# A change to a kernel

A Trainium2 kernel in raw Bass. Each change is traced through the code before it is run; then its result is given, and at the end why.

## The kernel

This version passes the check below. Parts that the changes do not touch are left out, as marked.

~~~python
import numpy as np
import concourse.bass as bass
from concourse import mybir
from contextlib import ExitStack
from collections import defaultdict
B, T, C, H, L, DH = 4, 1024, 256, 16, 64, 16
N = B * T
E, FF = 8, 512
NU = 16
GB = ((0, 1, 2), (3,))
GI = tuple(len(g) * T // 128 for g in GB)
HT = tuple(2 * n + E - 1 for n in GI)
HM = max(HT)
TILES = [(hf, i) for hf in range(2) for i in range(HT[hf])]
# ... lines 15 to 27 stand in the diff
    def add(self, *item):
        self.order.append(item)
    def job(self, *key):
        while self.held[self.turn % 3]:
            self.turn += 1
        k = self.turn % 3
        self.turn += 1
# ... lines 35 to 40 stand in the diff
        self.mark("act_x" if who == "A" else "dve_x", "f", *key)
class Lane:
    def __init__(self, most=1000):
        self.items, self.most = [], most
    def add(self, key, gen, weight, begin, end):
        self.items.append([key, gen, weight, begin, end, 0.0])
# ... lines 47 to 57 left out
    def finish(self, key):
        while any(it[0] == key for it in self.items):
            try:
                next(self.items[0][1])
            except StopIteration:
# ... lines 63 to 69 stand in the diff
                add("fold", i, a)
                job("fold", i, a)
# ... lines 72 to 84 left out
    def project(u):
        for ph in range(4):
# ... lines 87 to 97 stand in the diff
                else:
                    mark("act_part", "h", u, ch)
                    mark("pool_rope", "D", u, ch)
# ... lines 101 to 121 stand in the diff
        yield 0.6
    def rstd(key):
        mark("rs", "rs", *key)
        add("rs0", *key)
# ... lines 126 to 143 stand in the diff
        add("el", b)
# ... lines 145 to 157 left out
        for part in "jklmnopq":
# ... lines 159 to 170 left out
    def clear_rows():
        for hf in range(2):
# ... lines 173 to 200 stand in the diff
            add("ot", u, q)
            job("ot", u, q)
            emptied("D", "ot", u, q)
# ... lines 204 to 210 left out
    U = 4608
    lanes = [Lane(1), Lane(), Lane(1), Lane(1), Lane()]
    lanes[4].add(("z", 0), clear_rows(), sum(HT), U * 1, U * 11)
    lanes[3].add(("r", 0), after(route(0)), 57, U * 13.07, U * 14.785)
    for u in range(NU):
# ... lines 216 to 222 stand in the diff
            lanes[2].add(("e", u // 4 - 1), batch_end(u // 4 - 1), 14, U * u + 1503, U * u + (2.0 if u < 12 else 0.674) * U)
    base = 0
    def spread(cols):
        for lane in lanes:
            lane.upto(base + cols)
# ... lines 228 to 233 left out
    for u in range(NU):
# ... lines 235 to 244 left out
        lanes[0].finish(("p", u + 2))
# ... lines 246 to 252 stand in the diff
        i0 = 8 * GB[hf][0]
# ... lines 254 to 274 left out
    early, late = rest(), combine(0, (24,))
# ... lines 276 to 325 left out
    def wait_ge(self, sem, value):
        if self.past.get(sem.name, 0) < value:
            self.past[sem.name] = value
            self.e.wait_ge(sem, value)
def program(nc, x, xT, wdT, wup_q, wup_k, wup_v, wc, cst, rope, rwT, rb, temp, wg, wp, wo, xs0, xs1, ys0, ys1, out):
    f32, f32r, bf, i32 = mybir.dt.float32, mybir.dt.float32r, mybir.dt.bfloat16, mybir.dt.int32
    ALU = mybir.AluOpType
    ACT = mybir.ActivationFunctionType
    AX = mybir.AxisListType.X
    NEG = -3.0e38
    xs, ys = (xs0, xs1), (ys0, ys1)
    pl_ = plan()
    order, at = pl_.order, pl_.at
    ctx = ExitStack()
    with ctx:
        def sb(name, shape, dt=f32, c=ctx):
            return c.enter_context(nc.sbuf_tensor(name, shape, dt))
# ... lines 343 to 364 stand in the diff
        lg = sb("lg", [128, 32, E])
# ... lines 366 to 376 left out
        dgm = sb("dgm", [24, 24])
# ... lines 378 to 382 left out
        WC = sb("WC", [128, 2, C + E])
# ... lines 384 to 394 stand in the diff
        ctx.enter_context(att)
# ... lines 396 to 403 left out
        XT1 = xt_("XT1")
# ... lines 405 to 418 stand in the diff
        att.close()
        W = sb("W", [128, E * WSZ])
        WH, WL = sb("WH", [128, 3, 2 * FF]), sb("WL", [128, 3, 2 * FF])
        xg, xh, xl = sb("xg", [128, 3, C]), sb("xh", [128, 2, 2, 128]), sb("xl", [128, 2, 2, 128])
# ... lines 423 to 425 left out
        def bank(*key):
            return X[:, pl_.bank[key], :]
        def claim(q, *key):
            was = pl_.before[key]
# ... lines 430 to 435 stand in the diff
            return q, kb, off, 512 - off
        def bcast_e(v, n):
            return v.unsqueeze(2).to_broadcast([128, n, E])
        def route_views(hf):
            nb, ni, i0 = len(GB[hf]), GI[hf], 8 * GB[hf][0]
            l = lg[:, i0:i0 + ni, :]
            l4 = l.rearrange("p (b i) e -> p b i e", b=nb)
            R = [r[:, 0:ni, :] for r in rt]
            Q = [r[:, 0:ni] for r in rs]
            Z = [r[:, 0:E] for r in re_]
# ... lines 446 to 452 left out
        @block.sync
# ... lines 454 to 460 stand in the diff
                    e.dma_start(UP[64 * a:64 * a + 64, i, 16 * a:16 * a + 16], w).then_inc(d_w[i], 16)
                e.dma_start(WD[i][:, :, :], wdT[i].rearrange("(j p) c -> p j c", p=128)).then_inc(d_w[i], 16)
            e.dma_start(XT[0][:, :, :], xTv[:, :, 0:T]).then_inc(d_xt[0], 16)
            e.dma_start(RP[:, :, :], rope).then_inc(d_c, 16)
            e.dma_start(WC[:, :, 0:C], wc.rearrange("(k p) n -> p k n", p=128)).then_inc(d_c, 16)
            e.dma_start(RW[:, :, :], rwT.rearrange("(k p) n -> p k n", p=128)).then_inc(d_c, 16)
            e.dma_start(RBT[:, 0:E], rb.partition_broadcast(128)).then_inc(d_c, 16)
# ... lines 468 to 488 stand in the diff
                    for sl in range(3):
                        for which, src in ((0, qo[sl]), (1, ko[sl])):
                            for h in range(2):
                                e.dma_start(KQ[s][64 * h + 16 * sl:64 * h + 16 * sl + 16, which, :, :],
                                            src[64 * which + 32 * h:64 * which + 32 * h + 32, :]).then_inc(d_kq[s], 16)
                elif kind == "mt":
# ... lines 495 to 510 stand in the diff
                    q.wait_ge(pool_init, 1)
# ... lines 512 to 521 stand in the diff
                    for i in range(loaded, 20 if u == 14 else 24):
                        src, w = ((wg, FF), (wp, FF), (wo, C))[i % 3]
                        e.dma_start(W[:, i * 1024:i * 1024 + 1024].rearrange("p (k f) -> p k f", f=w),
                                    src[i // 3].rearrange("(k p) f -> p k f", p=128)).then_inc(d_fw, 16)
                    loaded = 20
                elif kind == "moe":
                    q.wait_ge(pe_pv, 192)
                    q.wait_ge(pe_x, at["x", "ot", 15, 1])
                elif kind == "fe":
                    j, = a
                    hf, i = TILES[j]
                    q.wait_ge(d_sc[hf], 32 * GI[hf])
# ... lines 534 to 541 left out
                elif kind == "co":
# ... lines 543 to 545 left out
                    else:
                        q.wait_ge(dve_co, at["co", n])
                    e.dma_start(out[n * 128:(n + 1) * 128, :], x1[:, n, :]).then_inc(d_o, 16)
            q.wait_ge(d_o, 16 * 32)
# ... lines 550 to 556 stand in the diff
                    b = claim(q, "fold", i, h)
# ... lines 558 to 588 left out
                elif kind == "pj":
                    u, ch, phase = a
# ... lines 591 to 621 stand in the diff
                    q.wait_ge(dve_mm, u + 1)
# ... lines 623 to 652 stand in the diff
                    u, h = a
                    b = claim(q, "ot", u, h)
                    q.wait_ge(act_o, 2 * u + h + 1)
                    for i in range(4):
                        t = e.transpose(b[:, i * 128:i * 128 + 128], ot[:, i * 128:i * 128 + 128], ident)
# ... lines 658 to 675 stand in the diff
                    nb, ni, i0, l, l4, R, Q, Z, Z2 = route_views(hf)
                    if step == "d":
                        b = claim(q, "r", hf, r, "d")
                        q.wait_ge(dve_z2, 3 * hf + r + 1)
                        e.transpose(b[0:nb * E, 0:128], Z2[0], ident).then_inc(pe_x, 1)
# ... lines 681 to 687 stand in the diff
                        e.matmul(b[:, 0:ni * E], ones, R[0].rearrange("p i e -> p (i e)"), start=True, stop=True).then_inc(pe_x, 1)
# ... lines 689 to 739 left out
        def _(e):
            q = Queue(e)
            e.preload_act_table_set("natural_log_exp_and_others")
            for kind, *a in order:
# ... lines 744 to 747 left out
                elif kind == "rw":
                    q.wait_ge(pe_x, at["x", "rw1"])
                    e.copy(WCT[:, :, :], bank("rw1").rearrange("p (a c) -> p a c", a=2)).then_inc(act_x, 1)
                elif kind == "pj":
# ... lines 752 to 785 stand in the diff
                    if u or h:
                        q.wait_ge(pe_x, at["x", "ot", u if h else u - 1, 1 - h])
# ... lines 788 to 799 stand in the diff
                    ve, r, tmp, nm = (lnr[i][:, 0:n] for i in range(4))
                    q.wait_ge(dve_ve, k)
                    e.activation(tmp, ve, ACT.Ln).then_inc(act_ln, 1)
                    q.wait_ge(act_ln, 2 * k - 1)
                    e.activation(r, tmp, ACT.Exp, scale=-0.5).then_inc(act_ln, 1)
                elif kind == "r":
                    hf, r, step = a
                    nb, ni, i0, l, l4, R, Q, Z, Z2 = route_views(hf)
# ... lines 808 to 856 left out
                elif kind == "co":
                    n, i = a
                    if i % 2:
                        q.wait_ge(dve_nm, 5 + (n >= 24))
                        e.activation(x1[:, n, :], x1[:, n, :], ACT.Identity, bias=lnr[3][:, i:i + 1],
                                     scale=lnr[1][:, i:i + 1]).then_inc(act_co, 1)
        @block.vector
        def _(e):
            q = Queue(e)
            chained = 0
            def link(t):
                nonlocal chained
                chained += 1
                t.then_inc(dve_c, 1)
# ... lines 871 to 881 left out
            e.memset(UP[:, :, :], 0.0).then_inc(dve_init, 1)
            e.memset(O[:, :], 0.0)
# ... lines 884 to 892 stand in the diff
                    b = bank("we", i)
                    q.wait_ge(pe_x, at["x", "we", i])
                    for ct in range(2):
                        src = b[:, ct * 256:ct * 256 + 256]
# ... lines 897 to 903 left out
                elif kind == "rw":
# ... lines 905 to 910 left out
                    e.tensor_copy(WC[:, :, C:C + E], bank("rw2")[:, 0:2 * E].rearrange("p (c e) -> p c e", c=2)).then_inc(dve_x, 1)
                    link(e.tensor_scalar(RBT[:, E:E + 1], RBT[:, E:E + 1], 0.1, None, ALU.max))
# ... lines 913 to 958 stand in the diff
                    b, g = u // 4, u % 4
                    q.wait_ge(pe_x, at["x", "ot", u, h])
                    if u or h:
                        q.wait_ge(dve_x, at["f", "ot", u if h else u - 1, 1 - h])
# ... lines 963 to 969 stand in the diff
                    b, n = a
                    z, d, p = x1[:, b * 8 + n, :], lg[:, b * 8 + n, :], n % 2
# ... lines 972 to 978 stand in the diff
# ... lines 979 to 982 left out
                elif kind == "rs0":
                    n = a[-1]
                    k = at["rs", *a]
                    ve = lnr[0][:, 0:n]
# ... lines 987 to 996 left out
                elif kind == "rs1":
                    n = a[-1]
                    k = at["rs", *a]
                    ve, r, tmp, nm = (lnr[i][:, 0:n] for i in range(4))
# ... lines 1001 to 1171 left out
        def _(e):
# ... lines 1173 to 1176 left out
            e.iota(REV[:, :], pattern=[[-1, E]], base=E, channel_multiplier=0, allow_small_or_imprecise_dtypes=True).then_inc(pool_init, 1)
            for kind, *a in order:
                if kind == "pj":
# ... lines 1180 to 1192 stand in the diff
                    elif phase == 3:
                        q.wait_ge(act_part, at["h", u, ch])
                        e.tensor_tensor(pl[:, cs].bitcast(f32r), t1[:, ch, :], ph[:, cs], ALU.subtract).then_inc(pool_rope, 1)
                elif kind == "s":
# ... lines 1197 to 1204 stand in the diff
                    q.wait_ge(dve_nm, b + 1)
# ... lines 1206 to 1218 left out
                elif kind == "sp":
# ... lines 1220 to 1222 left out
                    if n == 0:
# ... lines 1224 to 1227 left out
                        e.tensor_tensor(WL[:, w, :].bitcast(f32r), W[:, bass.ds(ex * WSZ, 2 * FF)], WH[:, w, :],
                                        ALU.subtract).then_inc(pool_wl, 1)
                elif kind == "cw":
                    hf, = a
# ... lines 1232 to 1238 stand in the diff
                        q.wait_ge(dve_yg, n - 3)
# ... lines 1240 to 1244 left out
def kernel(**inputs):
    import concourse.bacc as bacc
    from concourse.bass_utils import run_bass_kernel_spmd
# ... lines 1248 to 1256 stand in the diff
    rope = np.zeros((16, 2, T), np.float32)
    rope[:8, 0] = 1.0
# ... lines 1259 to 1271 stand in the diff
    }
# ... lines 1273 to 1281 left out
~~~

## The check

Each version is built for the chip and then run in the instruction-level simulator with its race detector on. The run must end, and the outputs must be finite and agree with the reference within bounds. A version can fail by a data race, a semaphore race, a deadlock, NaN or inf, wrong values, a read of memory that it has not written, or a refusal by the build. The simulator fills memory that was never written with NaN and refuses most reads of bytes that still belong to an earlier tile.

## Change 1, to the kernel above

~~~diff
--- before.py
+++ after.py
@@ -15,13 +15,18 @@
 NT = len(TILES)
 WSZ = 2 * FF * 2 + 4 * C
 STEPS = [(q, kb) for q in range(2) for kb in range(4 * q + 4)]
-MAXES = [(p, qb, k0, min((qb + 1) * 128, k0 + 512)) for p in range(2) for qb in range(8)
-         for k0 in range(0, (qb + 1) * 128, 512)]
+ROWS = (0, 2, 4, 6, 1, 5, 3, 7)
+BANKS = (([(7, 0, 512, 0)], 28, 1), ([(7, 512, 1024, 0)], 29, 1), ([(6, 0, 512, 0)], 15, 1),
+         ([(4, 512, 640, 0), (6, 512, 896, 128)], 11, 4), ([(5, 0, 512, 0)], 23, 1),
+         ([(1, 0, 256, 0), (5, 512, 768, 256)], 18, 4), ([(4, 0, 512, 0)], 8, 1), ([(3, 0, 512, 0)], 24, 1),
+         ([(0, 0, 128, 0), (2, 0, 384, 128)], 3, 4))
+MAXES = [(p, *bank) for p in range(2) for bank in BANKS]
 EDGE = [n for n, (q, kb) in enumerate(STEPS) if kb >= 4 * q]
 class Plan:
     def __init__(self):
         self.order, self.at, self.count = [], {}, defaultdict(int)
         self.bank, self.before, self.left, self.held, self.turn = {}, {}, [None] * 3, [False] * 3, 0
+        self.score = {}
     def mark(self, sem, *key):
         self.count[sem] += 1
         self.at[key] = self.count[sem]
@@ -35,6 +40,8 @@
         self.held[k] = True
         self.bank[key], self.before[key] = k, self.left[k]
         self.mark("pe_x", "x", *key)
+    def sjob(self, *key):
+        self.score[key] = len(self.score)
     def emptied(self, who, *key):
         k = self.bank[key]
         self.held[k], self.left[k] = False, (who, *key)
@@ -63,7 +70,7 @@
                 self.items.pop(0)
 def plan():
     p = Plan()
-    add, mark, job, emptied = p.add, p.mark, p.job, p.emptied
+    add, mark, job, emptied, sjob = p.add, p.mark, p.job, p.emptied, p.sjob
     def fold():
         for i in range(3):
             for a in range(2):
@@ -87,11 +94,8 @@
             for ch in range(2):
                 add("pj", u, ch, ph)
                 if ph == 0:
-                    job("pj", u, ch)
-                    emptied("A", "pj", u, ch)
+                    sjob("pj", u, ch)
                     mark("pool_rope", "A", u, ch)
-                elif ph == 1:
-                    mark("dve_swap", "swap", u, ch)
                 elif ph == 2:
                     mark("pool_rope", "B", u, ch)
                     mark("pool_rope", "C", u, ch)
@@ -101,21 +105,20 @@
                 yield 1
         add("pd", u)
     def values(b):
-        for i in range(8):
+        for i in range(4):
             add("v", b, i)
-            job("v", b, i)
-            emptied("A", "v", b, i)
-            yield 0.5
+            sjob("v", b, i)
+            yield 1
     def maxima(u):
-        for n, (p, qb, k0, k1) in enumerate(MAXES):
+        for n in range(len(MAXES)):
             add("m", u, n)
             for a in range(2):
                 job("m", u, n, a)
             for a in range(2):
                 emptied("D", "m", u, n, a)
-            yield (k1 - k0) / 480 + 0.14
+            yield 1
         add("mm", u)
-        yield 1.159
+        yield 0.5
         add("mt", u)
         job("mt", u)
         emptied("D", "mt", u)
@@ -126,18 +129,22 @@
         yield 0.6
         add("rs1", *key)
     def batch_end(b):
-        for i in range(9):
-            if i < 8:
+        for i in range(5):
+            if i < 4:
                 add("et", b, i)
-                job("et", b, i)
-                emptied("A", "et", b, i)
-                yield 0.4
+                if b < B - 1:
+                    sjob("et", b, i)
+                else:
+                    job("et", b, i)
+                    emptied("A", "et", b, i)
+                yield 0.8
             if i == 0:
                 continue
-            add("ep", b, i - 1)
-            job("ep", b, i - 1)
-            emptied("D", "ep", b, i - 1)
-            yield 1.0
+            for n in (2 * i - 2, 2 * i - 1):
+                add("ep", b, n)
+                job("ep", b, n)
+                emptied("D", "ep", b, n)
+                yield 1.0
         yield from rstd(("e", b, 8))
         add("en", b)
         yield 1.5
@@ -173,28 +180,28 @@
             for h in range(HT[hf]):
                 add("z", hf, h)
                 yield 1
-    pending = []
+    pending, late = [], []
+    def values_product():
+        u, n = late.pop(0)
+        add("pv", u, n)
+        q, kb = STEPS[n]
+        if kb == 4 * q + 3:
+            add("oc", u, q)
+            pending.append((u, q))
     def attend(u, spread):
-        cols, late = 0, None
-        def pv(n):
-            add("pv", u, n)
-            q, kb = STEPS[n]
-            if kb == 4 * q + 3:
-                add("oc", u, q)
-                pending.append((u, q))
+        cols = 0
         for n, (q, kb) in enumerate(STEPS):
             w = 512 - max(0, kb * 128 - q * 512)
             for pr in range(2):
                 add("s", u, n, pr)
+                sjob("s", u, n, pr)
                 spread(cols + (0.35, 0.484)[pr] * w)
             turn_out()
-            if late is not None:
-                pv(late)
+            if len(late) == 2:
+                values_product()
             cols += w
-            late = n
+            late.append((u, n))
             spread(cols)
-        pv(late)
-        spread(4608)
     def turn_out():
         while pending:
             u, q = pending.pop(0)
@@ -216,7 +223,7 @@
         if u + 2 < NU:
             lanes[0].add(("p", u + 2), project(u + 2), 8, U * u - 1785 * (u > 0), U * u + 3214)
         if u + 1 < NU:
-            lanes[1].add(("m", u + 1), maxima(u + 1), 27, U * u - 300 * (u > 0), U * (u + 1) - 300)
+            lanes[1].add(("m", u + 1), maxima(u + 1), 19.1, U * u - 900 * (u > 0), U * (u + 1) - 900)
         if u % 4 == 2 and u // 4 + 1 < B:
             lanes[2].add(("v", u // 4 + 1), values(u // 4 + 1), 4, U * u, U * u + 4000)
         if u % 4 == 0 and u:
@@ -246,7 +253,9 @@
         lanes[1].finish(("m", u + 1))
         if u % 4 == 3:
             lanes[2].finish(("v", b + 1))
-    turn_out()
+    while late:
+        values_product()
+        turn_out()
     lanes[3].finish(("r", 0))
     add("moe")
     def combine(hf, groups):
@@ -343,22 +352,22 @@
         def sem(name):
             return ctx.enter_context(nc.semaphore(name))
         pe_x, pe_s, pe_pv, pe_up = (sem(n) for n in ("pe_x", "pe_s", "pe_pv", "pe_up"))
-        act_x, act_p, act_o, act_part, act_fn, act_ln, act_w, act_relu, act_ca, act_co, act_xh = (
-            sem("act_" + n) for n in ("x", "p", "o", "part", "fn", "ln", "w", "relu", "ca", "co", "xh"))
-        dve_x, dve_swap, dve_mm, dve_mb, dve_init, dve_we, dve_c, dve_ve, dve_nm, dve_lg, dve_fn, dve_z2, dve_mask, dve_pos, dve_wgt, dve_eid, dve_co, dve_yg, dve_wl, dve_h = (
-            sem("dve_" + n) for n in ("x", "swap", "mm", "mb", "init", "we", "c", "ve", "nm", "lg", "fn", "z2", "mask", "pos",
+        act_x, act_s, act_o, act_part, act_fn, act_ln, act_w, act_relu, act_ca, act_co, act_xh = (
+            sem("act_" + n) for n in ("x", "s", "o", "part", "fn", "ln", "w", "relu", "ca", "co", "xh"))
+        dve_x, dve_mm, dve_init, dve_we, dve_c, dve_ve, dve_nm, dve_lg, dve_fn, dve_z2, dve_mask, dve_pos, dve_wgt, dve_eid, dve_co, dve_yg, dve_wl, dve_h = (
+            sem("dve_" + n) for n in ("x", "mm", "init", "we", "c", "ve", "nm", "lg", "fn", "z2", "mask", "pos",
                                       "wgt", "eid", "co", "yg", "wl", "h"))
         pool_rope, pool_init, pool_nrm, pool_wl, pool_tri = (sem("pool_" + n) for n in ("rope", "init", "nrm", "wl", "tri"))
         d_cst, d_c, d_x, d_z, d_fw, d_o = (sem("d_" + n) for n in ("cst", "c", "x", "z", "fw", "o"))
         d_w, d_kq, d_m, d_g, d_one = ([sem(f"d_{n}{i}") for i in range(3)] for n in ("w", "kq", "m", "g", "one"))
-        d_xt, d_sc = ([sem(f"d_{n}{i}") for i in range(2)] for n in ("xt", "sc"))
+        d_xt, d_sc, d_sw = ([sem(f"d_{n}{i}") for i in range(2)] for n in ("xt", "sc", "sw"))
         d_y = [[sem(f"d_y{hf}{i}") for i in range(2)] for hf in range(2)]
         d_cb = [sem(f"d_cb{i}") for i in range(4)]
         S = [ctx.enter_context(nc.psum_tensor(f"S{i}", [128, 2, 512], f32)) for i in range(2)]
         O = ctx.enter_context(nc.psum_tensor("O", [128, 512], f32))
         X = ctx.enter_context(nc.psum_tensor("X", [128, 3, 512], f32))
-        CST = sb("CST", [128, 5, 128])
-        ident, maskd, upper, ones = (CST[:, i, :] for i in range(4))
+        CST = sb("CST", [128, 3, 128])
+        ident, upper, ones = (CST[:, i, :] for i in range(3))
         x1 = sb("x1", [128, 32, 256])
         wgt = sb("wgt", [128, 2, 32])
         posi = sb("posi", [128, 2, 32], i32)
@@ -384,11 +393,10 @@
         UP = sb("UP", [128, 3, 32])
         ot = sb("ot", [128, 512])
         rec = sb("rec", [128, 4, 4])
-        yT = sb("yT", [128, 2, 2, 128])
-        mx = sb("mx", [128, 2, 32, 2])
-        MQ = sb("MQ", [128, 512], bf)
+        yT = sb("yT", [128, 2, 2, 2, 128])
+        mx = sb("mx", [128, 2, 4, 32])
+        BM = sb("BM", [128, 4, 128], bf)
         mm_ = sb("mm", [128, 32])
-        mT = sb("mT", [32, 2, 128])
         mb = sb("mb", [32, 2, 2, 128])
         zt = sb("zt", [128, C])
         att = ExitStack()
@@ -405,14 +413,14 @@
         RP = sb("RP", [128, 2, T], c=att)
         WE = sb("WE", [128, 2, 3 * C + E], c=att)
         tr, tq, t1 = (sb(n, [128, 2, 512], c=att) for n in ("tr", "tq", "t1"))
-        ph, pl = (sb(n, [128, T], c=att) for n in ("ph", "pl"))
+        ph, pl = (n[:, :, :].rearrange("p a t -> p (a t)") for n in (tr, t1))
         with ExitStack() as before:
-            WD2 = sb("WD2", [128, 8, C], c=before)
+            WD2, BMF = sb("WD2", [128, 8, C], c=before), sb("BMF", [128, 4, 128], c=before)
         KQ2 = kq_("KQ2")
         KQ0 = kq_("KQ0")
         with ExitStack() as before:
             FT, WCT = sb("FT", [128, 3, 2, C], c=before), sb("WCT", [128, 2, C], c=before)
-        P = sb("P", [128, 2, 2, 2, 512], c=att)
+        P = sb("P", [128, 2, 3, 2, 512], c=att)
         V1 = sb("V1", [128, 8, H, 17], c=att)
         XT, V, KQ, WD = [XT0, XT1], [V0, V1], [KQ0, KQ1, KQ2], [WD0, WD1, WD2]
         yn = [yn0, yn1[:, :].rearrange("p (i c) -> p i c", i=8)]
@@ -430,6 +438,15 @@
             if was:
                 q.wait_ge(act_x if was[0] == "A" else dve_x, at["f", *was[1:]])
             return bank(*key)
+        def half(*key):
+            return S[pl_.score[key] % 2]
+        def claim_half(q, *key):
+            k = pl_.score[key]
+            if k >= 2:
+                q.wait_ge(act_s, k - 1)
+            return half(*key)
+        def scored(*key):
+            return pl_.score[key] + 1
         def width(n):
             q, kb = STEPS[n]
             off = max(0, kb * 128 - q * 512)
@@ -454,7 +471,8 @@
         def _(e):
             q = Queue(e)
             xTv = xT.rearrange("(k p) t -> p k t", p=128)
-            e.dma_start(CST[:, :, :], cst).then_inc(d_cst, 16)
+            e.dma_start(CST[:, :, :], cst[:, 0:3, :]).then_inc(d_cst, 16)
+            e.dma_start(BMF[:, :, :], cst[:, 3:7, :]).then_inc(d_cst, 16)
             q.wait_ge(dve_init, 1)
             for i, w in enumerate((wup_q, wup_k, wup_v)):
                 for a in range(2):
@@ -468,21 +486,32 @@
             e.dma_start(RBT[:, E:E + 1], temp.partition_broadcast(128)).then_inc(d_c, 16)
             e.dma_start(XT[1][:, :, :], xTv[:, :, T:2 * T]).then_inc(d_xt[1], 16)
             e.dma_start(x1[:, :, :], x.rearrange("(i p) c -> p i c", p=128)).then_inc(d_x, 16)
-            q.wait_ge(d_cst, 16)
+            q.wait_ge(d_cst, 32)
             for i in range(3):
                 if i:
                     q.wait_ge(pe_x, at["x", "fold", 2, 1])
+                    q.wait_ge(dve_init, 2)
                 for a in range(2):
                     for n in range(2):
                         e.dma_start(KQ[i][64 * a + 48 + n:64 * a + 49 + n, 1, :, :].rearrange("o p (q t) -> o (p q) t", q=8),
-                                    CST[0:16, 3, :]).then_inc(d_one[i], 16)
+                                    CST[0:16, 2, :]).then_inc(d_one[i], 16)
             loaded = 0
             for kind, *a in order:
-                if kind == "pd":
+                if kind == "pj" and a[2] == 1:
+                    u, ch, phase = a
+                    q.wait_ge(act_s, scored("pj", u, ch))
+                    if u:
+                        q.wait_ge(d_kq[(u - 1) % 3], 192 * ((u - 1) // 3 + 1))
+                    else:
+                        q.wait_ge(dve_init, 2)
+                    for row in range(16, 128, 32):
+                        e.dma_start(tr[row:row + 8, ch, :], tq[row + 8:row + 16, ch, :]).then_inc(d_sw[ch], 16)
+                        e.dma_start(tr[row + 8:row + 16, ch, :], tq[row:row + 8, ch, :]).then_inc(d_sw[ch], 16)
+                elif kind == "pd":
                     u, = a
                     s = u % 3
                     if u >= 3:
-                        q.wait_ge(pe_s, 24 * (u - 2))
+                        q.wait_ge(pe_s, scored("s", u - 3, 11, 1))
                     q.wait_ge(pe_x, at["x", "fold", 2, 1])
                     q.wait_ge(pool_rope, at["D", u, 1])
                     qo, ko = (ph, ph, pl), (ph, pl, ph)
@@ -495,16 +524,16 @@
                     u, = a
                     s = u % 3
                     if u >= 3:
-                        q.wait_ge(pe_s, 24 * (u - 2))
-                    q.wait_ge(dve_mb, u + 1)
+                        q.wait_ge(pe_s, scored("s", u - 3, 11, 1))
+                    q.wait_ge(dve_x, at["f", "mt", u])
                     for n in range(2):
                         for h in range(2):
                             e.dma_start(KQ[s][64 * h + 48 + n:64 * h + 49 + n, 0, :, :].rearrange("o p (q t) -> o (p q) t", q=8),
                                         mb[16 * h:16 * h + 16, u % 2, n, :]).then_inc(d_m[s], 16)
                 elif kind == "xt":
                     b, = a
-                    q.wait_ge(pe_x, at["x", "pj", 4 * (b - 2) + 3, 1])
-                    q.wait_ge(pe_x, at["x", "v", b - 2, 7])
+                    q.wait_ge(pe_s, scored("pj", 4 * (b - 2) + 3, 1))
+                    q.wait_ge(pe_s, scored("v", b - 2, 3))
                     e.dma_start(XT[b % 2][:, :, :], xTv[:, :, b * T:(b + 1) * T]).then_inc(d_xt[b % 2], 16)
                 elif kind == "z":
                     hf, h = a
@@ -512,10 +541,10 @@
                     e.dma_start(xs[hf][h * 128:h * 128 + 128, :], zt[:, :]).then_inc(d_z, 16)
                 elif kind == "fw":
                     u, = a
-                    q.wait_ge(pe_s, 24 * u)
-                    q.wait_ge(pe_x, at["x", "pj", 15, 1])
-                    q.wait_ge(pe_x, at["x", "v", 3, 7])
-                    q.wait_ge(pe_x, at["x", "et", 2, 7])
+                    q.wait_ge(pe_s, scored("s", u - 1, 11, 1))
+                    q.wait_ge(pe_s, scored("pj", 15, 1))
+                    q.wait_ge(pe_s, scored("v", 3, 3))
+                    q.wait_ge(pe_s, scored("et", 2, 3))
                     q.wait_ge(pe_pv, 12 * 12)
                     q.wait_ge(pool_rope, at["D", 15, 1])
                     q.wait_ge(d_kq[0], 192 * 6)
@@ -550,7 +579,7 @@
         @block.tensor
         def _(e):
             q = Queue(e)
-            q.wait_ge(d_cst, 16)
+            q.wait_ge(d_cst, 32)
             for kind, *a in order:
                 if kind == "fold":
                     i, h = a
@@ -591,31 +620,39 @@
                     if phase:
                         continue
                     n, g = u // 4, u % 4
-                    b = claim(q, "pj", u, ch)
+                    b = claim_half(q, "pj", u, ch)
                     q.wait_ge(d_xt[n % 2], 16 * (n // 2 + 1))
                     q.wait_ge(dve_x, at["f", "we", 1])
                     for kt in range(2):
-                        t = e.matmul(b, WE[:, kt, g * 128:g * 128 + 128], XT[n % 2][:, kt, ch * 512:ch * 512 + 512],
+                        t = e.matmul(b[:, 0, :], WE[:, kt, g * 128:g * 128 + 128], XT[n % 2][:, kt, ch * 512:ch * 512 + 512],
                                      start=kt == 0, stop=kt == 1)
-                    t.then_inc(pe_x, 1)
+                    t.then_inc(pe_s, 1)
                 elif kind == "v":
                     n, i = a
-                    b = claim(q, "v", n, i)
+                    b = claim_half(q, "v", n, i)
                     q.wait_ge(d_xt[n % 2], 16 * (n // 2 + 1))
                     q.wait_ge(dve_x, at["f", "rw0"])
-                    for kt in range(2):
-                        t = e.matmul(b[:, 0:264], XT[n % 2][:, kt, i * 128:i * 128 + 128], WE[:, kt, 512:776], start=kt == 0, stop=kt == 1)
-                    t.then_inc(pe_x, 1)
+                    for h in range(2):
+                        j = 256 * i + 128 * h
+                        for kt in range(2):
+                            t = e.matmul(b[:, h, 0:264], XT[n % 2][:, kt, j:j + 128], WE[:, kt, 512:776], start=kt == 0, stop=kt == 1)
+                    t.then_inc(pe_s, 1)
                 elif kind == "m":
                     u, n = a
-                    p, qb, k0, k1 = MAXES[n]
-                    two = [claim(q, "m", u, n, h) for h in range(2)]
+                    p, segments, slot, many = MAXES[n]
                     q.wait_ge(d_kq[u % 3], 192 * (u // 3 + 1))
-                    for h, b in enumerate(two):
-                        rows = slice(64 * h, 64 * h + 48)
-                        e.matmul(b[:, 0:k1 - k0], KQ[u % 3][rows, 0, p, qb * 128:qb * 128 + 128].bitcast(f32r),
-                                 KQ[u % 3][rows, 1, p, k0:k1].bitcast(f32r),
-                                 start=True, stop=True).then_inc(pe_x, 1)
+                    q.wait_ge(dve_init, 2)
+                    for h in range(2):
+                        b = claim(q, "m", u, n, h)
+                        rows, both = slice(64 * h, 64 * h + 48), slice(64 * h, 64 * h + 64)
+                        for qb, k0, k1, c in segments:
+                            c1, edge = c + k1 - k0, k1 == (qb + 1) * 128
+                            t = e.matmul(b[:, c:c1], KQ[u % 3][rows, 0, p, qb * 128:qb * 128 + 128].bitcast(f32r),
+                                         KQ[u % 3][rows, 1, p, k0:k1].bitcast(f32r), start=True, stop=not edge, skip_group_check=True)
+                            if edge:
+                                e.matmul(b[:, c1 - 128:c1], BM[both, 0, :], BM[both, 2, :], start=False, stop=False, skip_group_check=True)
+                                t = e.matmul(b[:, c1 - 64:c1], BM[both, 1, :], BM[both, 3, 64:128], start=False, stop=True, skip_group_check=True)
+                        t.then_inc(pe_x, 1)
                 elif kind == "mt":
                     u, = a
                     b = claim(q, "mt", u)
@@ -623,30 +660,29 @@
                     e.transpose(b[0:32, 0:128], mm_[:, :], ident).then_inc(pe_x, 1)
                 elif kind == "s":
                     u, n, pr = a
-                    s, g = u % 3, 12 * u + n
+                    s = u % 3
                     qh, kb, off, w = width(n)
-                    if g:
-                        q.wait_ge(act_p, 2 * g + pr - 1)
+                    b = claim_half(q, "s", u, n, pr)
                     q.wait_ge(d_kq[s], 192 * (u // 3 + 1))
                     q.wait_ge(d_m[s], 64 * (u // 3 + 1))
                     q.wait_ge(d_one[s], 64)
                     for h in range(2):
                         rows = slice(64 * h, 64 * h + 50)
-                        t = e.matmul(S[pr][:, h, 0:w], KQ[s][rows, 1, pr, kb * 128:kb * 128 + 128].bitcast(f32r),
+                        t = e.matmul(b[:, h, 0:w], KQ[s][rows, 1, pr, kb * 128:kb * 128 + 128].bitcast(f32r),
                                      KQ[s][rows, 0, pr, qh * 512 + off:qh * 512 + 512].bitcast(f32r), start=True, stop=True)
                     t.then_inc(pe_s, 1)
                 elif kind == "pv":
                     u, n = a
                     b, g, k = u // 4, u % 4, 12 * u + n
                     qh, kb, off, w = width(n)
-                    q.wait_ge(act_p, 2 * k + 2)
+                    q.wait_ge(act_s, scored("s", u, n, 1))
                     if n in EDGE:
                         q.wait_ge(pool_tri, 2 * (8 * u + EDGE.index(n) + 1))
-                    q.wait_ge(act_x, at["f", "v", b, 7])
+                    q.wait_ge(act_s, scored("v", b, 3))
                     if kb == 0:
                         q.wait_ge(act_o, 2 * u + qh)
                     for j in range(4):
-                        t = e.matmul(O[32 * j:32 * j + 17, off:512], V[b % 2][:, kb, g * 4 + j, :], P[:, j // 2, k % 2, j % 2, 0:w],
+                        t = e.matmul(O[32 * j:32 * j + 17, off:512], V[b % 2][:, kb, g * 4 + j, :], P[:, j // 2, k % 3, j % 2, 0:w],
                                      start=kb == 0, stop=kb == 4 * qh + 3, skip_group_check=True)
                     t.then_inc(pe_pv, 1)
                 elif kind == "ot":
@@ -658,18 +694,23 @@
                     t.then_inc(pe_x, 1)
                 elif kind == "et":
                     n, i = a
-                    b = claim(q, "et", n, i)
                     q.wait_ge(dve_x, at["f", "ot", 4 * n + 3, 1])
-                    for kt in range(2):
-                        t = e.transpose(b[:, kt * 128:kt * 128 + 128], yn[n % 2][:, i, kt * 128:kt * 128 + 128], ident)
-                    t.then_inc(pe_x, 1)
+                    b = claim_half(q, "et", n, i)[:, 0, :] if n < B - 1 else claim(q, "et", n, i)
+                    for h in range(2):
+                        for kt in range(2):
+                            j = 256 * h + 128 * kt
+                            t = e.transpose(b[:, j:j + 128], yn[n % 2][:, 2 * i + h, kt * 128:kt * 128 + 128], ident)
+                    t.then_inc(pe_s if n < B - 1 else pe_x, 1)
                 elif kind == "ep":
                     n, i = a
                     b = claim(q, "ep", n, i)
-                    q.wait_ge(act_x, at["f", "et", n, i])
+                    if n < B - 1:
+                        q.wait_ge(act_s, scored("et", n, i // 2))
+                    else:
+                        q.wait_ge(act_x, at["f", "et", n, i // 2])
                     q.wait_ge(dve_x, at["f", "rw2"])
                     for kt in range(2):
-                        t = e.matmul(b[:, 0:264], yT[:, i % 2, kt, :], WC[:, kt, :], start=kt == 0, stop=kt == 1)
+                        t = e.matmul(b[:, 0:264], yT[:, i // 2 % 2, i % 2, kt, :], WC[:, kt, :], start=kt == 0, stop=kt == 1)
                     t.then_inc(pe_x, 1)
                 elif kind == "r":
                     hf, r, step = a
@@ -681,7 +722,7 @@
                     elif step == "f":
                         b = claim(q, "r", hf, r, "f")
                         q.wait_ge(dve_mask, 4 * hf + r + 1)
-                        e.matmul(b[:, 0:nb * E], CST[0:nb * E, 3, :], dgm[0:nb * E, 0:nb * E], start=True, stop=True).then_inc(pe_x, 1)
+                        e.matmul(b[:, 0:nb * E], CST[0:nb * E, 2, :], dgm[0:nb * E, 0:nb * E], start=True, stop=True).then_inc(pe_x, 1)
                     elif step == "h":
                         b = claim(q, "r", hf, r, "h")
                         q.wait_ge(act_fn, at["fn", hf, r, "g"])
@@ -752,34 +793,33 @@
                     u, ch, phase = a
                     cs = slice(ch * 512, ch * 512 + 512)
                     if phase == 0:
-                        q.wait_ge(pe_x, at["x", "pj", u, ch])
+                        q.wait_ge(pe_s, scored("pj", u, ch))
                         if u:
                             q.wait_ge(pool_rope, at["B", u - 1, ch])
-                        e.copy(tq[:, ch, :], bank("pj", u, ch)).then_inc(act_x, 1)
+                        e.copy(tq[:, ch, :], half("pj", u, ch)[:, 0, :]).then_inc(act_s, 1)
                     elif phase == 3:
                         q.wait_ge(pool_rope, at["C", u, ch])
-                        if u:
-                            q.wait_ge(d_kq[(u - 1) % 3], 192 * ((u - 1) // 3 + 1))
                         e.copy(ph[:, cs].bitcast(f32r), t1[:, ch, :]).then_inc(act_part, 1)
                 elif kind == "v":
                     b, i = a
-                    X_ = bank("v", b, i)
-                    q.wait_ge(pe_x, at["x", "v", b, i])
+                    b2 = half("v", b, i)
+                    q.wait_ge(pe_s, scored("v", b, i))
                     q.wait_ge(dve_init, 2)
                     if b >= 2:
                         q.wait_ge(pe_pv, 48 * (b - 1))
-                    e.copy(V[b % 2][:, i, :, 0:16], X_[:, 0:256].rearrange("p (h d) -> p h d", h=H))
-                    e.copy(lg[:, b * 8 + i, :], X_[:, 256:264]).then_inc(act_x, 1)
+                    e.copy(V[b % 2][:, 2 * i:2 * i + 2, :, 0:16], b2[:, :, 0:256].rearrange("p i (h d) -> p i h d", h=H))
+                    j = b * 8 + 2 * i
+                    e.copy(lg[:, j:j + 2, :], b2[:, :, 256:264]).then_inc(act_s, 1)
                 elif kind == "s":
                     u, n, pr = a
                     g = 12 * u + n
                     w = width(n)[3]
-                    q.wait_ge(pe_s, 2 * g + pr + 1)
-                    if g >= 2:
-                        q.wait_ge(pe_pv, g - 1)
+                    q.wait_ge(pe_s, scored("s", u, n, pr))
+                    if g >= 3:
+                        q.wait_ge(pe_pv, g - 2)
                     elif g == 0:
                         q.wait_ge(pe_x, at["x", "rw2"])
-                    e.activation(P[:, pr, g % 2, :, 0:w], S[pr][:, :, 0:w], ACT.Exp, scale=0.25).then_inc(act_p, 1)
+                    e.activation(P[:, pr, g % 3, :, 0:w], half("s", u, n, pr)[:, :, 0:w], ACT.Exp, scale=0.25).then_inc(act_s, 1)
                 elif kind == "oc":
                     u, h = a
                     q.wait_ge(pe_pv, 12 * u + (4 if h == 0 else 12))
@@ -788,12 +828,16 @@
                     e.copy(ot[:, :], O[:, :]).then_inc(act_o, 1)
                 elif kind == "et":
                     b, i = a
-                    q.wait_ge(pe_x, at["x", "et", b, i])
                     if i >= 2:
-                        q.wait_ge(pe_x, at["x", "ep", b, i - 2])
+                        q.wait_ge(pe_x, at["x", "ep", b, 2 * i - 3])
                     elif b:
-                        q.wait_ge(pe_x, at["x", "ep", b - 1, i + 6])
-                    e.copy(yT[:, i % 2, :, :], bank("et", b, i)[:, 0:256].rearrange("p (k t) -> p k t", k=2)).then_inc(act_x, 1)
+                        q.wait_ge(pe_x, at["x", "ep", b - 1, 2 * i + 5])
+                    if b < B - 1:
+                        q.wait_ge(pe_s, scored("et", b, i))
+                        e.copy(yT[:, i % 2, :, :, :], half("et", b, i)[:, 0, :].rearrange("p (i k t) -> p i k t", i=2, k=2)).then_inc(act_s, 1)
+                    else:
+                        q.wait_ge(pe_x, at["x", "et", b, i])
+                        e.copy(yT[:, i % 2, :, :, :], bank("et", b, i).rearrange("p (i k t) -> p i k t", i=2, k=2)).then_inc(act_x, 1)
                 elif kind == "rs0":
                     n = a[-1]
                     k = at["rs", *a]
@@ -884,9 +928,9 @@
             e.memset(mx[:, :, :, :], NEG)
             for v in V:
                 e.memset(v[:, :, :, 16], 1.0)
-            e.memset(MQ[:, 0:384], 0.0)
-            q.wait_ge(d_cst, 16)
-            e.tensor_copy(MQ[:, 384:512], maskd).then_inc(dve_init, 1)
+            e.memset(tr[:, :, :], 0.0)
+            q.wait_ge(d_cst, 32)
+            e.tensor_copy(BM[:, :, :], BMF[:, :, :]).then_inc(dve_init, 1)
             for kind, *a in order:
                 if kind == "we":
                     i, = a
@@ -913,46 +957,37 @@
                     linked()
                     link(e.reciprocal(RBT[:, E + 1:E + 2], RBT[:, E:E + 1]))
                     ts(RBT[:, 0:E], RBT[:, 0:E], RBT[:, E + 1:E + 2], ALU.mult)
-                elif kind == "pj":
-                    u, ch, phase = a
-                    if phase == 1:
-                        q.wait_ge(act_x, at["f", "pj", u, ch])
-                        if u:
-                            q.wait_ge(pool_rope, at["C", u - 1, ch])
-                        e.stream_shuffle(tr[:, ch, :], tq[:, ch, :], [i ^ 2 for i in range(32)]).then_inc(dve_swap, 1)
                 elif kind == "m":
                     u, n = a
-                    p, qb, k0, k1 = MAXES[n]
-                    w = k1 - k0
+                    p, segments, slot, many = MAXES[n]
                     if u >= 2:
                         q.wait_ge(dve_mm, u - 1)
                     for h in range(2):
-                        b, i = bank("m", u, n, h), 16 * h + 8 * p + qb
                         q.wait_ge(pe_x, at["x", "m", u, n, h])
-                        if k1 < (qb + 1) * 128:
-                            t = e.tensor_reduce(mx[:, u % 2, i, 0:1], b[:, 0:w], AX, ALU.max)
-                        else:
-                            t = e.tensor_tensor_reduce(b[:, 0:w], b[:, 0:w], MQ[:, 512 - w:512], 1.0, NEG, ALU.add, ALU.max,
-                                                       mx[:, u % 2, i, 1:2])
-                        t.then_inc(dve_x, 1)
+                        e.tensor_reduce(mx[:, u % 2, 2 * h + p, slot:slot + many], bank("m", u, n, h).rearrange("p (n k) -> p n k", n=many),
+                                        AX, ALU.max).then_inc(dve_x, 1)
                 elif kind == "mm":
                     u, = a
                     q.wait_ge(dve_x, at["f", "m", u, len(MAXES) - 1, 1])
                     if u:
                         q.wait_ge(pe_x, at["x", "mt", u - 1])
-                    e.tensor_reduce(mm_[:, :], mx[:, u % 2, :, :], AX, ALU.max).then_inc(dve_mm, 1)
+                    into = mm_[:, :].rearrange("q (h j i o) -> q o h i j", h=4, j=2, i=2)
+                    e.tensor_reduce(mm_[:, :].rearrange("q (h r o) -> q o h r", h=4, r=4)[:, 0],
+                                    mx[:, u % 2, :, 0:16].rearrange("q h (r n) -> q h r n", n=4), AX, ALU.max)
+                    e.tensor_reduce(into[:, 1], mx[:, u % 2, :, 16:32].rearrange("q h (i j n) -> q h i j n", i=2, j=2), AX,
+                                    ALU.max).then_inc(dve_mm, 1)
                 elif kind == "mt":
                     u, = a
                     s = u % 2
                     q.wait_ge(pe_x, at["x", "mt", u])
                     if u >= 2:
-                        q.wait_ge(dve_mb, u - 1)
+                        q.wait_ge(dve_x, at["f", "mt", u - 2])
                         q.wait_ge(d_m[(u - 2) % 3], 64 * ((u - 2) // 3 + 1))
-                    e.tensor_scalar(mT[:, s, :], bank("mt", u)[0:32, 0:128], -1.0, None, ALU.mult).then_inc(dve_x, 1)
-                    q.wait_ge(dve_x, at["f", "mt", u])
-                    link(e.tensor_copy(mb[:, s, 0, :].bitcast(f32r), mT[:, s, :]))
+                    m = bank("mt", u)[0:32, 0:128]
+                    link(e.tensor_scalar(mb[:, s, 0, :].bitcast(f32r), m, -1.0, None, ALU.mult))
                     linked()
-                    e.tensor_tensor(mb[:, s, 1, :].bitcast(f32r), mT[:, s, :], mb[:, s, 0, :], ALU.subtract).then_inc(dve_mb, 1)
+                    e.scalar_tensor_tensor(out=mb[:, s, 1, :].bitcast(f32r), in0=m, scalar=-1.0, in1=mb[:, s, 0, :], op0=ALU.mult,
+                                           op1=ALU.subtract).then_inc(dve_x, 1)
                 elif kind == "ot":
                     u, h = a
                     v = bank("ot", u, h).rearrange("p (a h d) -> p a h d", a=4, h=4)
@@ -963,7 +998,7 @@
                     link(e.reciprocal(rec[:, :, :], v[:, :, :, 16]))
                     linked()
                     if b >= 2:
-                        q.wait_ge(pe_x, at["x", "et", b - 2, 7])
+                        q.wait_ge(pe_s, scored("et", b - 2, 3))
                     e.tensor_tensor(yn[b % 2][:, h * 4:h * 4 + 4, g * 64:g * 64 + 64].rearrange("p a (h d) -> p a h d", h=4),
                                     v[:, :, :, 0:16], rec[:, :, :].unsqueeze(3).to_broadcast([128, 4, 4, 16]), ALU.mult).then_inc(dve_x, 1)
                 elif kind == "ep":
@@ -972,7 +1007,7 @@
                     bk = bank("ep", b, n)
                     q.wait_ge(pe_x, at["x", "ep", b, n])
                     q.wait_ge(d_x, 16)
-                    q.wait_ge(act_x, at["f", "v", b, 7])
+                    q.wait_ge(act_s, scored("v", b, 3))
                     linked()
                     link(e.tensor_tensor(z, bk[:, 0:256], z, ALU.add))
                     e.tensor_tensor(d, bk[:, 256:264], d, ALU.add).then_inc(dve_x, 1)
@@ -1180,13 +1215,13 @@
                     u, ch, phase = a
                     cs = slice(ch * 512, ch * 512 + 512)
                     if phase == 0:
-                        q.wait_ge(act_x, at["f", "pj", u, ch])
+                        q.wait_ge(act_s, scored("pj", u, ch))
                         q.wait_ge(d_c, 80)
                         if u:
-                            q.wait_ge(pool_rope, at["D", u - 1, ch])
+                            q.wait_ge(d_kq[(u - 1) % 3], 192 * ((u - 1) // 3 + 1))
                         e.tensor_tensor(t1[:, ch, :], tq[:, ch, :], RP[:, 0, cs], ALU.mult).then_inc(pool_rope, 1)
                     elif phase == 2:
-                        q.wait_ge(dve_swap, at["swap", u, ch])
+                        q.wait_ge(d_sw[ch], 128 * (u + 1))
                         e.tensor_tensor(tr[:, ch, :], tr[:, ch, :], RP[:, 1, cs], ALU.mult).then_inc(pool_rope, 1)
                         q.wait_ge(pool_rope, at["B", u, ch])
                         e.tensor_tensor(t1[:, ch, :], t1[:, ch, :], tr[:, ch, :], ALU.add).then_inc(pool_rope, 1)
@@ -1197,8 +1232,8 @@
                     u, n, pr = a
                     if n in EDGE:
                         g = 12 * u + n
-                        q.wait_ge(act_p, 2 * g + pr + 1)
-                        e.affine_select(P[:, pr, g % 2, :, 0:128], P[:, pr, g % 2, :, 0:128], pattern=[[0, 2], [1, 128]],
+                        q.wait_ge(act_s, scored("s", u, n, pr))
+                        e.affine_select(P[:, pr, g % 3, :, 0:128], P[:, pr, g % 3, :, 0:128], pattern=[[0, 2], [1, 128]],
                                         compare_op=ALU.is_ge, fill=zero, base=0, channel_multiplier=-1).then_inc(pool_tri, 1)
                 elif kind == "en":
                     b, = a
@@ -1232,7 +1267,7 @@
                     for s_ in range(2):
                         q.wait_ge(d_y[hf][s_], 16 * sum(t[0] == hf and k % 2 == s_ for k, t in enumerate(TILES)))
                     q.wait_ge(dve_pos, 2 * hf + 2)
-                    q.wait_ge(pe_x, at["x", "et", 3, 7])
+                    q.wait_ge(pe_x, at["x", "et", 3, 3])
                 elif kind == "cg":
                     n, = a
                     if n >= 4:
@@ -1248,9 +1283,10 @@
     a = {k: np.asarray(v) for k, v in inputs.items()}
     c = np.ascontiguousarray
     p = np.arange(128)
-    cst = np.stack([np.eye(128), np.where(p[None, :] <= p[:, None], 0.0, -3.0e38),
-                    np.where(p[:, None] < p[None, :], 1.0, 0.0), np.ones((128, 128)),
-                    np.where(p[None, :] >= p[:, None], 0.0, -3.0e38)], 1).astype(np.float32)
+    r64 = p[:, None] % 64
+    sel = [np.where(p[None, :] == r64 + 64 * i, 1.0, 0.0) for i in range(2)]
+    later = [np.where(p[None, :] > r64 + 64 * i, -3.0e38, 0.0) for i in range(2)]
+    cst = np.stack([np.eye(128), np.where(p[:, None] < p[None, :], 1.0, 0.0), np.ones((128, 128)), *sel, *later], 1).astype(np.float32)
     inv = (1.0 / np.float32(10000.0) ** (np.arange(0, 8, 2, dtype=np.float32) / np.float32(8))).astype(np.float32)
     fr = np.arange(T, dtype=np.float32)[:, None] * inv[None, :]
     cos, sin = (f(np.concatenate([fr, fr], 1)).astype(np.float32).T for f in (np.cos, np.sin))
@@ -1259,13 +1295,14 @@
     rope[8:, 0] = cos
     rope[8::2, 1] = -sin[0::2]
     rope[9::2, 1] = sin[1::2]
-    rope = c(np.tile(np.repeat(rope, 2, 0), (4, 1, 1)))
+    perm = [*range(8), *range(8, 16, 2), *range(9, 16, 2)]
+    rope = c(np.tile(np.repeat(rope[perm], 2, 0), (4, 1, 1)))
     x = a["L0_attn_x"].reshape(N, C)
     wdT = np.stack([a[f"L0_attn_W{n}_down"].T for n in "qkv"])
     arrays = {
         "x": c(x), "xT": c(x.T), "wdT": c(wdT),
-        "wup_q": c(np.concatenate([a["L0_attn_Wq_up_c"], a["L0_attn_Wq_up_e"]], 1)),
-        "wup_k": c(np.concatenate([a["L0_attn_Wk_up_c"], a["L0_attn_Wk_up_e"]], 1)),
+        "wup_q": c(np.concatenate([a["L0_attn_Wq_up_c"], a["L0_attn_Wq_up_e"]], 1)[:, perm]),
+        "wup_k": c(np.concatenate([a["L0_attn_Wk_up_c"], a["L0_attn_Wk_up_e"]], 1)[:, perm]),
         "wup_v": c(a["L0_attn_Wv_up"]), "wc": c(a["L0_attn_Wc"]), "cst": cst, "rope": rope,
         "rwT": c(a["L0_ffn_router_w"].T), "rb": c(a["L0_ffn_router_b"]), "temp": c(a["L0_ffn_temperature"]),
         "wg": c(a["L0_ffn_wg"]), "wp": c(a["L0_ffn_wp"]), "wo": c(a["L0_ffn_wo"]),
~~~

### Trace

1. Hunks in order.
- MAXES becomes packed BANKS with ROWS and slots; `sjob` numbers uses of S.
- Phase 1 of `pj`, `v`, `et` (b<3) and `s` share S. `v` and `et` work in pairs. `pv` lags by two steps.
- `act_s` replaces `act_p`; `d_sw` is added; `dve_swap` and `dve_mb` go.
- CST 5→3, yT doubled, mx reshaped, MQ→BM, mT gone.
- `ph` and `pl` become views of `tr` and `t1`. BMF sits beside WD2. P has 3 slots.
- `half` and `claim_half` are added.
- Sync does the swap by DMA, and its waits are renamed.
- PE adds mask matmuls. ACT, DVE and Pool waits are renamed, and `mm` uses two reduces.
- Host constants and the rope permutation change.

2. Do the S halves alternate safely? `claim_half` waits `act_s` ≥ k-1. Use k=2 needs count 1 (score 0 copied), and k=3 needs 2. `sjob` follows each `add`, and ACT and PE both walk `order`, so each increments once per score in score order. `pj` raises it at phase 0 only, `v` on its second copy, `et` only for b<3. The counts close.

3. P slots: `if g >= 3: q.wait_ge(pe_pv, g - 2)`. g=3 needs pv 0, g=100 needs pv 97, g=191 needs pv 188. The plan emits pv(g-3) during step g-1, before s(g), so there is no cycle. The final `while late` drains the last two.

4. Swap: 4 row groups times 2 DMAs times 16 is 128 per unit and channel, matching `128 * (u + 1)`. Each waits for the `tq` copy, and `tq` is rewritten only after "B" of u-1, which follows the `d_sw` wait. Rows 0–15 of each block of `tr` are zeroed first and later hold finite `ph` values; RP[:,1] is 0 there. The permutation leaves pairs 8 rows apart after the repeat, as the swap assumes.

5. Is aliasing `ph` to `tr` and `pl` to `t1` ordered? ACT writes `ph` after "C", when `tr` has been consumed. Pool subtracts in place after `act_part`. The next unit's swap DMA and Pool "A" both wait `d_kq[(u-1)%3]` at 192·((u-1)//3+1), and 3·2·2·16 = 192. Both buffers are free by then.

6. Mask matmuls: BM slots 0 and 1 select row m=r64 or m=r64+64. Slots 2 and 3 put -3e38 at n above that row. The second adds only to columns 64:128. A score plus -3e38 stays finite in fp32. In a shared bank the second segment's `start=True` clears bits after the first segment is complete; the Trainium skill's page "PSUM — Partial Sum Buffer" says such a matmul clears bits and leaves data. The two halves use different banks.

7. Slots: row 0 uses slot 3; row 2 uses 4–6; row 4 uses 8, 11; row 6 uses 12–15; row 1 uses 18, 19; row 5 uses 20, 21, 23; row 3 uses 24; row 7 uses 28, 29. The even reduce writes columns 0, 2, 4, 6. The odd one maps (i,j)=(0,0),(0,1),(1,0),(1,1) to columns 1, 5, 3, 7. Unused slots hold NEG. The maxima land correctly.

8. yT: `et` i≥2 waits for ep 2i-3, the last reader of its slot; i=0 of the next batch waits for ep 5 and i=1 for ep 7. `ep` indexes `[i // 2 % 2, i % 2]`. Closed. BMF and WD2 take 10,240 bytes under KQ2, whose first writers wait for `dve_init` 2 and fold (2,1).

9. Removing `ph` and `pl` takes 2·1024·4 = 8192 bytes per partition out of `att` ahead of KQ2 and KQ0, and P grows by 8192 after them. Who relies on those addresses? After `att.close()`, W is placed over the same space, and `fw` fills it while attention still runs: chunk i covers bytes 4096·i to 4096·i+4095. `range(loaded, 20 if u == 14 else 24)` is unchanged, so unit 14 writes bytes 0–81,919 and the next call writes up to 98,303.

10. Which KQ is live? Unit 14 uses KQ[14 % 3] = KQ2; unit 15 uses KQ0; unit 13 uses KQ1. The `fw` waits cover s(u-1), pj 15, v 3, et 2, pv 144, D 15 and d_kq[0]. For u=14 that frees KQ1, the XT pair, V0, yn0, WE, RP, tr, tq and t1, but neither s(14) nor s(15). The limit 20 therefore exists to keep W out of KQ2 in unit 14; 24 is all the chunks of W, which must stay out of KQ0 in unit 15.

11. Bytes before KQ2. The first allocations of `att` are left out, but the waits name what lies under W: XT0 8192, V0 8·16·17·4 = 8704, KQ1 16,384, yn0 8192, XT1 8192. Printed are RP 8192, WE 2·776·4 = 6208, and tr, tq, t1 12,288. The sum is 76,352. With ph and pl KQ2 began at 84,544, above 81,920, and KQ0 at 100,928, above 98,304. That agrees with both constants of the passing code: 84,544/4096 = 20.6, hence 20.

12. After the change, KQ2 begins at 76,352 and ends at 92,736, where KQ0 begins. Chunk 18 covers 73,728–77,823 and chunk 19 covers 77,824–81,919, so both write into KQ2 while PE's `s` of unit 14 reads it as stationary and moving operand. The last call's chunks 22 and 23 (90,112–98,303) reach KQ0 while unit 15 reads it.

13. Does another wait cover it? The `fw` call for 14 waits only for `scored("s", 13, 11, 1)`; s(14, …) follows in `order`, and nothing makes PE wait for `d_fw` before it. The 24-chunk call likewise waits for s(14), not s(15). A left-out buffer of at least 5568 bytes ahead of KQ2 would be needed to avoid the first overlap. yn1 is not a natural candidate, since batch 3 still uses it and `fw` does not wait for it.

14. Total space: P +8192, ph and pl -8192, yT +2048, mx +512, mT -1024, CST -1024, giving net +512 bytes. The total cannot be formed from the printed lines.

15. Weighing: the S rotation, aliases, masks and maxima all close. The remaining fault is placement: weight loads overlap the live KQ2, then KQ0, with nothing ordering DMA writes against PE reads. A race report on these bytes would come before any comparison of values. The doubt lies in the hidden `att` allocations. The forecast is a data race.

Verdict before the run: it fails with a data race (chance of passing: 23 in 100).

### Result

The version deadlocked.

~~~text
DeadlockException: Deadlock detected!
simulate(): machine quiescent with 25 timeline(s) still parked — deadlock:
  core 0 I-106: parked on SemWait { wait: SyncWait { sync_type: semaphore, id: 133, ant_name: Some("pool_rope"), wait_mode: sem_ge_imm, wait_value: Some(10), wait_reg: None }, receive_overhead_ns: 0 }
  core 0 I-11345: parked on SemWait { wait: SyncWait { sync_type: semaphore, id: 133, ant_name: Some("pool_rope"), wait_mode: sem_ge_imm, wait_value: Some(6), wait_reg: None }, receive_overhead_ns: 8 }
  core 0 I-1241: parked on SemWait { wait: SyncWait { sync_type: semaphore, id: 104, ant_name: Some("act_x"), wait_mode: sem_ge_imm, wait_value: Some(7), wait_reg: None }, receive_overhead_ns: 12 }
  core 0 I-15182: parked on SemWait { wait: SyncWait { sync_type: semaphore, id: 100, ant_name: Some("pe_x"), wait_mode: sem_ge_imm, wait_value: Some(12), wait_reg: None }, receive_overhead_ns: 7 }
[cut]
~~~

## Trying a fix

The message, which is cut, shows waits for `pool_rope` 10 and 6. Step 1 of the trace recorded that `dve_swap` goes, but not what its removal does in `project`. The deleted `elif ph == 1:` had kept phase 1 out of the final `else:`, which marks "h" and "D". Unit 0 now counts A 1 and 2, false D 3 and 4, B and C of channel 0 at 5 and 6, those of channel 1 at 7 and 8, and true D at 9 and 10. Pool issues nothing for phase 1: after two A increments its first phase 2 product raises `pool_rope` to 3, and it then waits for B at 5. ACT's phase 3 wait for C is the 6; `pd` waits for D at 10. The `act_x` and `pe_x` waits are likely consequences. `act_part` is overcounted too. The plan must mark "h" and "D" in phase 3 only; the engine branches already name their phases.

~~~diff
--- before.py
+++ after.py
@@ -100,5 +100,5 @@
                     mark("pool_rope", "B", u, ch)
                     mark("pool_rope", "C", u, ch)
-                else:
+                elif ph == 3:
                     mark("act_part", "h", u, ch)
                     mark("pool_rope", "D", u, ch)
~~~

Unit 0 then counts A 1, 2, B and C 3 to 6, D 7, 8, as Pool increments them, and `act_part` rises once per channel, so this deadlock closes. No instruction or byte is added. The deadlock came before attention finished, so a second fault could have been hidden: the overlap of W with KQ2 and KQ0 that steps 9 to 13 argue from partly hidden sizes. That is the main doubt. Chance of passing: 60 in 100.

The patched version failed with a data race.

~~~text
RaceCondition: Single-core race (core 0)
WRITE(W) without proper synchronization with prior op READ(KQ2) which is PE instruction #3441, but this WRITE is only synchronized with PE instructions through #3436. The current op is SDMA packets on HWDGE queue of SP (qSPDynamicHW) engines 0,1,2,3,4,5,6,7,8,9,10,11,12,13,14,15 (#637 on engine 0).
Prior Instruction I-5841 :  PE Matmult wait:S[d_m2]>=320 out=[dt.float32@S0_set:[[1024, 128], [1, 512]]] in=[dt.float32r@KQ2_set:[[4096, 50], [1, 512]], dt.float32r@KQ2_set+2048:[[4096, 50], [1, 128]]] start_tensor_calc=True stop_tensor_calc=True tile_size=(64, 128) tile_position=(0, 0) 
[cut]
~~~

### A second try, on top of the first

The first fault is gone; one that it hid now shows, the one that steps 10 to 13 of the trace argue. The wait `d_m2` 320 is 64·(14//3+1), so the prior matmul is an `s` of unit 14 reading KQ2, and the write is a `fw` load into W. That call waits only for `s` of unit 13. Moving `ph` and `pl` off `att` lowered KQ2 and KQ0 by 8192 bytes while the chunk limits stayed. Loads of 4096 bytes must now stop 8192 bytes sooner: at 18 for unit 14, and at 22 while unit 15 reads KQ0. The last two chunks need a place after all of attention; the `moe` branch already waits for `pe_pv` 192, which PE raises after its last read of KQ0. Waiting for unit 14 before chunks 18 and 19 alone would leave KQ0 exposed.

~~~diff
--- before.py
+++ after.py
@@ -549,12 +549,16 @@
                     q.wait_ge(pool_rope, at["D", 15, 1])
                     q.wait_ge(d_kq[0], 192 * 6)
-                    for i in range(loaded, 20 if u == 14 else 24):
+                    for i in range(loaded, 18 if u == 14 else 22):
                         src, w = ((wg, FF), (wp, FF), (wo, C))[i % 3]
                         e.dma_start(W[:, i * 1024:i * 1024 + 1024].rearrange("p (k f) -> p k f", f=w),
                                     src[i // 3].rearrange("(k p) f -> p k f", p=128)).then_inc(d_fw, 16)
-                    loaded = 20
+                    loaded = 18
                 elif kind == "moe":
                     q.wait_ge(pe_pv, 192)
                     q.wait_ge(pe_x, at["x", "ot", 15, 1])
+                    for i in range(22, 24):
+                        src, w = ((wg, FF), (wp, FF), (wo, C))[i % 3]
+                        e.dma_start(W[:, i * 1024:i * 1024 + 1024].rearrange("p (k f) -> p k f", f=w),
+                                    src[i // 3].rearrange("(k p) f -> p k f", p=128)).then_inc(d_fw, 16)
                 elif kind == "fe":
                     j, = a
~~~

Unit 14's call now ends at byte 73,728 and unit 15's at 90,112, below the starts 76,352 and 92,736 that the trace computes; if 20 was the tightest old limit, both still fit. All 24 chunks load once, so `d_fw` still reaches 384. The risks are a left-out wait for `d_fw` that must pass before the `moe` step, an unusual hidden layout, or a further fault in code that the check has not yet reached. Chance of passing: 74 in 100.

The patched version passed the check.

The two runs confirm both faults: the deadlock went with `elif ph == 3:`, and the race went with the new load limits; no chip ran the patched version. It cures both. The starts 76,352 and 92,736 rest on left-out sizes, as the second forecast grants. Given up are the issue of chunks 18 and 19 in unit 14's call, since they now go in unit 15's, and the overlap of chunks 22 and 23 with unit 15. Allocating 8192 bytes ahead of KQ2 could instead keep the old limits, if space allows.

## Why change 1 failed

Two rules decide the case. A wait target computed by a plan stands for its event only if the marks up to it match the increments that the engines make up to that event. Here the marks ran ahead, and the increments that would have filled the count stood behind the wait itself. Before the change `elif ph == 1:` kept phase 1 away from the final `else:`.

A load into W is safe only over buffers whose last reads and writes it is ordered after, directly or through other waits. The old limits ensured that while `ph` and `pl` lay ahead of KQ2.

By the code a chip would hang too, since the target is unreachable; the Trainium skill's "Debugging Trainium Hangs" lists unsatisfiable semaphore waits as a cause.

The trace in hindsight. No step visited the `project` hunk's marks. Step 1 recorded only that "`dve_swap` and `dve_mb` go", and steps 4 and 5 argued from "A", "B" and "C" as events without numbering them. That assumed plan marks still equalled increments. Running `ph` through 0 to 3 gives five `pool_rope` marks per channel against four increments in the Pool code. The order of events that step 5 gives holds once the counts agree, but in this version its events after "A" are never all reached. Step 15 was false where it said that the aliases close and that the remaining fault is placement. Step 1 also names phase 1 of `pj` as sharing S; it is phase 0.

The finding of steps 9 to 13 was ranked first but lies at unit 14, after a certain stall in unit 0. It was real: once the counts agreed, the run reported the race on KQ2. The overlap with KQ0 was argued in step 12 and mended in the same patch; no run reported it separately. The patched version has neither fault in the check.

To carry over. When a branch is deleted from an if/elif chain that numbers semaphore targets, run the chain for every case value and compare marks with real increments per trip, since the removed case may fall into a final `else`. When a buffer ahead of a reused region is removed, recompute each limit that depended on the old addresses.
